# A change to a kernel

A Trainium2 kernel in raw Bass. Each change is traced through the code before it is run; then its result is given, and at the end why.

## The inputs

From the reference program:

~~~python
kernel_name = 'mk_gnn_preln_d1_gnn_r32_c66ab1'
~~~

The reference program's inputs, by name, type and shape:

~~~text
x: float32 [3125, 128]
src: int32 [53125]
dst: int32 [53125]
edge_attr_10: float32 [53125, 10]
edge_attr_4: float32 [53125, 4]
node_vec1: float32 [3125, 1]
L0_gnn_W_sc0: float32 [32, 32]
L0_gnn_W_sc1: float32 [32, 32]
L0_gnn_W_l10: float32 [32, 32]
L0_gnn_W_l11: float32 [32, 32]
L0_gnn_W_l20: float32 [64, 32]
L0_gnn_W_l21: float32 [64, 32]
L0_gnn_W_fc1: float32 [10, 100]
L0_gnn_W_fc2: float32 [100, 128]
~~~

## The kernel

This version passes the check below.

~~~python
import math
from contextlib import ExitStack
import concourse.bass as bass
from concourse import mybir
P = 128
NODES, FEAT, MUL = 3125, 128, 32
EDGES, BASIS, HID = 53125, 10, 100
CHUNKS = -(-NODES // P)
NP = CHUNKS * P
TQ = 4
QE = TQ * P
QUADS = -(-EDGES // QE)
BODY = 8
SLOTS = 8
EARLY = 4
TURNS = QUADS // BODY
TILES = QUADS * TQ
LEAD = 3
SLOTS_C = CHUNKS + LEAD
FLUSH_AT = (1, 4)
LAST_FLUSHED = 2 * TURNS - LEAD
WIN = 42
NK = 4
AHEAD = 7
AGG_CUTS = (0, 24, 50, 76)
LN_EPS = 1e-5
STD_AT = 3
WARM = 12
ROUND_UP = 0.51
assert QUADS % BODY == 0 and SLOTS == BODY and EARLY < AHEAD < SLOTS
C_SELF = math.sin(math.pi / 8) / math.sqrt(MUL)
C_AGG = (math.cos(math.pi / 8) / math.sqrt(2 * MUL) / math.sqrt(16.0)
         / math.sqrt(HID) / math.sqrt(MUL))
C_DOT = C_AGG / math.sqrt(3.0)
C_FC1 = 1.0 / math.sqrt(BASIS)
BATCHES = [(0, 4), (4, 8), (12, 13)]
GROUPS = [(c, min(4, CHUNKS - c)) for c in range(0, CHUNKS, 4)]
COLS = CHUNKS + EARLY * TQ
COL_BATCHES = BATCHES + [(CHUNKS + q * TQ, TQ) for q in range(EARLY)]
COL_GROUPS = GROUPS + [(CHUNKS + q * TQ, TQ) for q in range(EARLY)]
BATCH_OF = [next(i for i, (b, m) in enumerate(COL_BATCHES) if b <= c < b + m) for c, _ in COL_GROUPS]
W_IN, W_SELF, W_AGG, W_DOT = 0, 128, 256, 384
W_COLS = W_DOT + 3 * 64
C_IDENT, C_IOTA = 0, 128
C_DUE = C_IOTA + WIN
C_NODE_W = C_DUE + QUADS
C_ATTR = C_NODE_W + W_COLS
C_FC2 = C_ATTR + SLOTS_C
C_COLS = C_FC2 + P
def edge_conv_program(nc, x, consts, fc1_w, src_idx, dst_tiles, dst_quads,
                      edge_at, lengths, y_table, out):
    f32, i32 = mybir.dt.float32, mybir.dt.int32
    ALU = mybir.AluOpType
    ACT = mybir.ActivationFunctionType
    AX = mybir.AxisListType
    ctx = ExitStack()
    with ctx:
        def sb(name, shape, dt=f32):
            return ctx.enter_context(nc.sbuf_tensor(name, shape, dt))
        def pb(name):
            return ctx.enter_context(nc.psum_tensor(name, [P, 512], f32))
        def sem(name):
            return ctx.enter_context(nc.semaphore(name))
        out_sb = sb("out_sb", [P, SLOTS_C, FEAT])
        x_sb = out_sb[:, LEAD:, :]
        c_sb = sb("c_sb", [P, C_COLS])
        w_sb = c_sb[:, C_NODE_W:C_NODE_W + W_COLS]
        attr_all = c_sb[:, C_ATTR:C_ATTR + SLOTS_C]
        attr_sb = attr_all[:, LEAD:]
        fc2_sb = c_sb[0:HID, C_FC2:C_FC2 + P]
        stats = sb("stats", [P, COLS, 6])
        m_neg = sb("m_neg", [P, COLS])
        m_diff = sb("m_diff", [P, COLS])
        v_sum = sb("v_sum", [P, COLS])
        m_sq = sb("m_sq", [P, COLS])
        var = sb("var", [P, COLS])
        std = sb("std", [P, COLS])
        rstd = sb("rstd", [P, COLS])
        y_scale = sb("y_scale", [P, COLS])
        xn = sb("xn", [P, CHUNKS, FEAT])
        h_t = sb("h_t", [P, CHUNKS, P])
        y_sb = xn
        ones = sb("ones", [P, P])
        fc1_sb = sb("fc1_sb", [BODY * BASIS, BODY, HID])
        len_sb = sb("len_sb", [BODY * BASIS, (TURNS + 1) * QE])
        idx_sb = sb("idx_sb", [P, TILES + AHEAD * TQ], i32)
        idx_now = sb("idx_now", [P, SLOTS, TQ], i32)
        dst_sb = sb("dst_sb", [P, TILES + TQ], i32)
        dst_rel = sb("dst_rel", [P, TILES + TQ])
        ea_sb = sb("ea_sb", [P, TILES + TQ, NK])
        dq_sb = sb("dq_sb", [QUADS, QE], i32)
        q_min = sb("q_min", [QUADS, 1])
        q_max = sb("q_max", [QUADS, 1])
        q_span = sb("q_span", [QUADS, 1])
        diag = sb("diag", [QUADS, 2, QUADS])
        base_row = sb("base_row", [1, 1 + QUADS], i32)
        span_top = sb("span_top", [P, 1])
        rounds_sb = sb("rounds_sb", [P, 1], i32)
        slack = sb("slack", [P, QUADS])
        slack_min = sb("slack_min", [P, 1])
        one_round = sb("one_round", [P, 1])
        complete = sb("complete", [P, 1])
        again = sb("again", [P, 2], i32)
        h_sb = sb("h_sb", [HID, 2, QE])
        y_src = sb("y_src", [P, SLOTS, TQ, FEAT + 1])
        prod = sb("prod", [P, 2, TQ, 2, FEAT])
        sel = sb("sel", [P, 2, TQ, NK, WIN])
        agg = sb("agg", [P, NK, SLOTS_C * P])
        blank = sb("blank", [P, 1, 1])
        stage_sb = sb("stage_sb", [P, NK, P])
        fc1_ps = [pb(f"fc1_ps{i}") for i in range(2)]
        w_ps = [pb(f"w_ps{i}") for i in range(2)]
        agg_ps = [pb(f"agg_ps{i}") for i in range(2)]
        win_ps = pb("win_ps")
        flush_ps = pb("flush_ps")
        y_ps = w_ps + agg_ps
        self_ps = [flush_ps, agg_ps[1]]
        s_x = [sem(f"s_x{i}") for i in range(len(BATCHES))]
        s_const = sem("s_const")
        s_fc = sem("s_fc")
        s_idx = sem("s_idx")
        s_dst = sem("s_dst")
        s_dq = sem("s_dq")
        s_ea = sem("s_ea")
        s_len = sem("s_len")
        s_ones = sem("s_ones")
        s_zero = sem("s_zero")
        s_chain = sem("s_chain")
        s_diag = sem("s_diag")
        s_win = sem("s_win")
        s_rounds = sem("s_rounds")
        s_mean = sem("s_mean")
        s_var = sem("s_var")
        s_std = sem("s_std")
        s_warm = sem("s_warm")
        s_xn = sem("s_xn")
        s_xt = sem("s_xt")
        s_ht = sem("s_ht")
        s_y = sem("s_y")
        s_ysb = sem("s_ysb")
        s_table = sem("s_table")
        s_self = sem("s_self")
        s_skip = sem("s_skip")
        s_wscaled = sem("s_wscaled")
        idx_staged = sem("idx_staged")
        y_free = sem("y_free")
        quads_begun = sem("quads_begun")
        gathered = [sem(f"gathered{j}") for j in range(SLOTS)]
        fc1_done = sem("fc1_done")
        silu_done = sem("silu_done")
        fc2_done = sem("fc2_done")
        sel_done = sem("sel_done")
        prod_a_done = sem("prod_a_done")
        prod_b_done = sem("prod_b_done")
        agg_done = sem("agg_done")
        summed = sem("summed")
        moved = sem("moved")
        s_blank = sem("s_blank")
        s_again = sem("s_again")
        staged = sem("staged")
        stages = sem("stages")
        cleared = sem("cleared")
        mapped = sem("mapped")
        flushed = sem("flushed")
        s_out = sem("s_out")
        all_stored = sem("all_stored")
        ident = c_sb[:, C_IDENT:C_IDENT + P]
        iota = c_sb[:, C_IOTA:C_IOTA + WIN]
        x_rows = x[:, 0:FEAT].rearrange("(c p) f -> p c f", p=P)
        y_early = y_src[:, 0:EARLY, :, :].rearrange("p q t f -> p (q t) f")
        def columns(chunks, c, n):
            if c < CHUNKS:
                return chunks[:, c:c + n, :]
            return y_early[:, c - CHUNKS:c - CHUNKS + n, 0:FEAT]
        y_rows = y_table.rearrange("(c p) f -> p c f", p=P)
        out_rows = out.rearrange("(c p) f -> p c f", p=P)
        def last_chunks(c):
            return nc.s_assert_within(
                c, LEAD, SLOTS_C - 1,
                skip_runtime_bounds_check_because="first + count is SLOTS_C, as both come from one flag")
        def clear_agg(engine, part):
            cuts = [c * P // 4 for c in AGG_CUTS] + [SLOTS_C * P]
            where = agg[:, :, cuts[part]:cuts[part + 1]]
            if part < 2:
                engine.memset(where, 0.0).then_inc(s_zero, 1)
            else:
                engine.memzero(where).then_inc(s_zero, 1)
        block = ctx.enter_context(nc.Block())
        @block.sync
        def _(sp):
            def load_x(i):
                c, n = BATCHES[i]
                sp.dma_start(x_sb[:, c:c + n, :], x_rows[:, c:c + n, :]).then_inc(s_x[i], 16)
            sp.sem_inc(s_out, 16)
            sp.dma_start(idx_sb[:, :], src_idx).then_inc(s_idx, 16)
            load_x(0)
            sp.dma_start(c_sb[:, :], consts).then_inc(s_const, 16)
            load_x(1)
            load_x(2)
            sp.dma_start(dq_sb[:, :], dst_quads).then_inc(s_dq, 16)
            sp.dma_start(dst_sb[:, :], dst_tiles).then_inc(s_dst, 16)
            sp.dma_start(fc1_sb[:, :, :], fc1_w).then_inc(s_fc, 16)
            sp.dma_start(ea_sb[:, :, :], edge_at).then_inc(s_ea, 16)
            sp.dma_start(len_sb[:, :], lengths).then_inc(s_len, 16)
            for g, (c, n) in enumerate(GROUPS):
                sp.wait_ge(s_ysb, g + 1)
                sp.dma_start(y_rows[:, c:c + n, :], y_sb[:, c:c + n, :]).then_inc(s_table, 16)
            sp.wait_ge(s_again, 2)
            rounds = nc.sync.value_load(rounds_sb[0:1, 0:1], min_val=1, max_val=NP)
            first = nc.sync.value_load(again[0:1, 0:1], min_val=LEAD, max_val=LEAD + LAST_FLUSHED)
            count = nc.sync.value_load(again[0:1, 1:2], min_val=CHUNKS - LAST_FLUSHED, max_val=CHUNKS)
            with nc.sync.Fori(0, rounds) as r:
                with nc.sync.Fori(0, TURNS) as b:
                    turn = r * TURNS + b
                    sp.wait_ge(flushed, turn * 2 + 3)
                    sp.wait_ge(s_out, turn * 16 + 16)
                    sp.dma_start(out_rows[:, bass.ds(b * 2, 2), :],
                                 out_sb[:, bass.ds(b * 2, 2), :]).then_inc(s_out, 16)
            stores = rounds * TURNS + 1
            with nc.sync.Fori(0, count) as k:
                sp.wait_ge(flushed, rounds * (TURNS * 2) + k + 2)
                sp.wait_ge(s_out, stores * 16 + k * 16)
                c = last_chunks(first + k)
                sp.dma_start(out_rows[:, bass.ds(c, 1), :],
                             out_sb[:, bass.ds(c, 1), :]).then_inc(s_out, 16)
            sp.wait_ge(s_out, stores * 16 + count * 16)
            sp.sem_inc(all_stored, 1)
        @block.gpsimd
        def _(pool):
            nc.gpsimd.memset(blank[:, :, :], 0.0).then_inc(s_blank, 1)
            clear_agg(nc.gpsimd, 0)
            pool.wait_ge(s_idx, 16)
            for q in range(EARLY):
                for t in range(TQ):
                    pool.indirect_dma_start(
                        y_src[:, q, t, :], None, x[:, :],
                        bass.IndirectOffsetOnAxis(idx_sb[:, q * TQ + t:q * TQ + t + 1], 0),
                    ).then_inc(gathered[q], 16)
            nc.gpsimd.memset(out_sb[:, 0:LEAD, :], 0.0).then_inc(s_blank, 1)
            def gather(j, step):
                pool.wait_ge(idx_staged, step + 1)
                pool.wait_ge(y_free, step + 1)
                pool.sem_inc(quads_begun, 1)
                slot = (j + EARLY) % SLOTS
                for t in range(TQ):
                    pool.indirect_dma_start(
                        y_src[:, slot, t, 0:FEAT], None, y_table[:, :],
                        bass.IndirectOffsetOnAxis(idx_now[:, slot, t:t + 1], 0),
                    ).then_inc(gathered[slot], 16)
            pool.wait_ge(s_rounds, 1)
            rounds = nc.gpsimd.value_load(rounds_sb[0:1, 0:1], min_val=1, max_val=NP)
            pool.wait_ge(s_table, 16 * len(GROUPS))
            with nc.gpsimd.Fori(1, rounds * TURNS) as b:
                for j in range(BODY):
                    gather(j, b * BODY + j)
            for j in range(BODY - EARLY):
                gather(j, rounds * QUADS + j)
        @block.scalar
        def _(act):
            nc.scalar.preload_act_table(ACT.Sqrt)
            clear_agg(nc.scalar, 2)
            def stage(q_col, slot):
                nc.scalar.copy(idx_now[:, slot, :], idx_sb[:, q_col]).then_inc(idx_staged, 1)
            act.wait_ge(s_idx, 16)
            act.sem_inc(idx_staged, BODY)
            for q in range(EARLY, AHEAD):
                stage(slice(q * TQ, (q + 1) * TQ), q)
            def centre(g):
                c, n = COL_GROUPS[g]
                act.wait_ge(s_mean, BATCH_OF[g] + 1)
                for k in range(c, c + n):
                    nc.scalar.activation(columns(xn, k, 1), columns(x_sb, k, 1), ACT.Identity,
                                         bias=m_neg[:, k:k + 1], scale=2.0).then_inc(s_xn, 1)
            def relu(g):
                c, n = COL_GROUPS[g]
                act.wait_ge(s_xt, g + 1)
                nc.scalar.activation(columns(h_t, c, n),
                                     fc1_ps[g % 2][:, 0:n * P].rearrange("p (n f) -> p n f", f=P),
                                     ACT.Relu).then_inc(s_ht, 1)
            def deviations(c, n, count):
                act.wait_ge(s_var, count)
                nc.scalar.activation(std[:, c:c + n], var[:, c:c + n], ACT.Sqrt).then_inc(s_std, 1)
            for g in range(len(COL_GROUPS) + 1):
                if g < len(COL_GROUPS):
                    centre(g)
                if g == STD_AT:
                    deviations(0, CHUNKS, 1)
                if g >= 1:
                    relu(g - 1)
            deviations(CHUNKS, EARLY * TQ, 2)
            def silu(i):
                nc.scalar.activation(h_sb[:, i, :], fc1_ps[i][0:HID, :], ACT.Silu,
                                     scale=C_FC1).then_inc(silu_done, 1)
            act.wait_ge(fc1_done, 1)
            silu(0)
            clear_agg(nc.scalar, 3)
            act.wait_ge(s_rounds, 1)
            rounds = nc.scalar.value_load(rounds_sb[0:1, 0:1], min_val=1, max_val=NP)
            with nc.scalar.Fori(0, rounds) as r:
                with nc.scalar.Fori(0, TURNS) as b:
                    for j in range(BODY):
                        step = r * QUADS + b * BODY + j
                        act.wait_ge(fc1_done, step + 2)
                        silu((j + 1) % 2)
                        act.wait_ge(y_free, step + BODY + AHEAD + 1 - EARLY)
                        stage(bass.ds((b * BODY + j + AHEAD) * TQ, TQ), (j + AHEAD) % SLOTS)
        @block.vector
        def _(dve):
            links = [0]
            def link(ins):
                links[0] += 1
                ins.then_inc(s_chain, 1)
                dve.wait_ge(s_chain, links[0])
            def statistics(i):
                c, n = COL_BATCHES[i]
                if c < CHUNKS:
                    dve.wait_ge(s_x[i], 16)
                else:
                    dve.wait_ge(gathered[(c - CHUNKS) // TQ], 16 * TQ)
                for k in range(c, c + n):
                    last = nc.vector.bn_stats(stats[:, k, :], columns(x_sb, k, 1).rearrange("p o f -> p (o f)"))
                link(last)
                nc.vector.scalar_tensor_tensor(m_neg[:, c:c + n], stats[:, c:c + n, 1], -1.0,
                                               stats[:, c:c + n, 4], ALU.mult,
                                               ALU.subtract).then_inc(s_mean, 1)
            def variances(c, n):
                cs = slice(c, c + n)
                m0, v0, m1, v1 = (stats[:, cs, k] for k in (1, 2, 4, 5))
                nc.vector.tensor_tensor(v_sum[:, cs], v0, v1, ALU.add)
                link(nc.vector.tensor_tensor(m_diff[:, cs], m0, m1, ALU.subtract))
                nc.vector.tensor_scalar(v_sum[:, cs], v_sum[:, cs], 1.0 / FEAT, LN_EPS, ALU.mult, ALU.add)
                link(nc.vector.scalar_tensor_tensor(m_sq[:, cs], m_diff[:, cs], 0.25, m_diff[:, cs],
                                                    ALU.mult, ALU.mult))
                nc.vector.tensor_tensor(var[:, cs], m_sq[:, cs], v_sum[:, cs], ALU.add).then_inc(s_var, 1)
            def scales(c, n, attr_of, count):
                cs = slice(c, c + n)
                dve.wait_ge(s_std, count)
                link(nc.vector.reciprocal(rstd[:, cs], std[:, cs]))
                link(nc.vector.scalar_tensor_tensor(y_scale[:, cs], rstd[:, cs], 0.5, attr_of,
                                                    ALU.mult, ALU.mult))
            def table(g):
                c, n = COL_GROUPS[g]
                dve.wait_ge(s_y, g + 1)
                nc.vector.tensor_tensor(
                    columns(y_sb, c, n), y_ps[g % 4][:, 0:n * P].rearrange("p (c f) -> p c f", f=FEAT),
                    y_scale[:, c:c + n].unsqueeze(2).to_broadcast([P, n, FEAT]), ALU.mult).then_inc(s_ysb, 1)
            nc.vector.memset(ones[:, :], 1.0).then_inc(s_ones, 1)
            clear_agg(nc.vector, 1)
            dve.sem_inc(y_free, BODY + SLOTS - EARLY)
            dve.sem_inc(summed, 1)
            nb, ng = len(BATCHES), len(GROUPS)
            for i in range(nb):
                statistics(i)
            variances(0, CHUNKS)
            dve.wait_ge(s_const, 16)
            nc.vector.tensor_scalar(w_sb[:, W_SELF:W_AGG], w_sb[:, W_SELF:W_AGG], C_SELF, None,
                                    ALU.mult).then_inc(s_wscaled, 1)
            dve.wait_ge(s_dq, 16)
            nc.vector.tensor_reduce(q_min[:, :], dq_sb[:, :], AX.X, ALU.min)
            link(nc.vector.tensor_reduce(q_max[:, :], dq_sb[:, :], AX.X, ALU.max))
            link(nc.vector.tensor_tensor(q_span[:, :], q_max[:, :], q_min[:, :], ALU.subtract))
            for a, ends in enumerate((q_min, q_span)):
                last = nc.vector.tensor_scalar(diag[:, a, :], ident[0:QUADS, 0:QUADS], ends[:, 0:1], None,
                                               ALU.mult)
            last.then_inc(s_diag, 1)
            scales(0, CHUNKS, attr_sb, 1)
            statistics(nb)
            table(0)
            table(1)
            table(2)
            statistics(nb + 1)
            for g in range(3, ng):
                table(g)
            dve.wait_ge(s_win, 1)
            nc.vector.memset(base_row[:, 0:1], 0)
            nc.vector.tensor_scalar(base_row[:, 1:], win_ps[0:1, 0:QUADS], float(LEAD * P), None, ALU.add)
            nc.vector.tensor_tensor(slack[:, :], win_ps[:, 0:QUADS], c_sb[:, C_DUE:C_DUE + QUADS],
                                    ALU.subtract)
            link(nc.vector.tensor_reduce(span_top[:, :], win_ps[:, QUADS:2 * QUADS], AX.X, ALU.max))
            nc.vector.tensor_scalar(rounds_sb[:, :], span_top[:, :], 1.0 / WIN, ROUND_UP,
                                    ALU.mult, ALU.add).then_inc(s_rounds, 1)
            nc.vector.tensor_scalar(one_round[:, :], span_top[:, :], float(WIN), float(LAST_FLUSHED),
                                    ALU.is_lt, ALU.mult)
            link(nc.vector.tensor_reduce(slack_min[:, :], slack[:, :], AX.X, ALU.min))
            link(nc.vector.scalar_tensor_tensor(complete[:, :], slack_min[:, :], 0.0, one_round[:, :],
                                                ALU.is_ge, ALU.mult))
            nc.vector.tensor_scalar(again[:, 0:1], complete[:, :], float(LEAD), None,
                                    ALU.add).then_inc(s_again, 1)
            nc.vector.tensor_scalar(again[:, 1:2], complete[:, :], -1.0, float(CHUNKS), ALU.mult,
                                    ALU.add).then_inc(s_again, 1)
            dve.wait_ge(s_rounds, 1)
            dve.wait_ge(s_again, 2)
            rounds = nc.vector.value_load(rounds_sb[0:1, 0:1], min_val=1, max_val=NP)
            first = nc.vector.value_load(again[0:1, 0:1], min_val=LEAD, max_val=LEAD + LAST_FLUSHED)
            count = nc.vector.value_load(again[0:1, 1:2], min_val=CHUNKS - LAST_FLUSHED, max_val=CHUNKS)
            for q in range(2, EARLY):
                statistics(nb + q)
            variances(CHUNKS, EARLY * TQ)
            dve.wait_ge(s_dst, 16)
            nc.vector.tensor_tensor(
                dst_rel[:, 0:TILES].rearrange("p (q t) -> p q t", t=TQ),
                dst_sb[:, 0:TILES].rearrange("p (q t) -> p q t", t=TQ),
                win_ps[:, 0:QUADS].unsqueeze(2).to_broadcast([P, QUADS, TQ]), ALU.subtract)
            link(nc.vector.tensor_tensor(dst_rel[:, TILES:], dst_sb[:, TILES:],
                                         win_ps[:, 0:1].to_broadcast([P, TQ]), ALU.subtract))
            link(nc.vector.tensor_scalar(dst_rel[:, TILES:], dst_rel[:, TILES:], float(WIN), None,
                                         ALU.subtract))
            nc.vector.tensor_scalar(w_sb[:, W_AGG:W_DOT], w_sb[:, W_AGG:W_DOT], C_AGG, None, ALU.mult)
            for lo, hi, scale in ((0, 32, C_AGG), (32, 64, C_DOT), (64, 128, C_DOT)):
                last = nc.vector.tensor_scalar(w_sb[lo:hi, W_DOT:], w_sb[lo:hi, W_DOT:], scale, None,
                                               ALU.mult)
            last.then_inc(s_wscaled, 1)
            def build_sel(col, i):
                for t in range(TQ):
                    last = nc.vector.scalar_tensor_tensor(
                        sel[:, i, t, :, :],
                        iota.unsqueeze(1).to_broadcast([P, NK, WIN]),
                        dst_rel[:, bass.ds(col + t, 1)],
                        ea_sb[:, bass.ds(col + t, 1), :].rearrange("p o k -> p (o k)").unsqueeze(2)
                        .to_broadcast([P, NK, WIN]),
                        ALU.is_equal, ALU.mult)
                last.then_inc(sel_done, 1)
            dve.wait_ge(s_ea, 16)
            build_sel(0, 0)
            scales(CHUNKS, EARLY * TQ, y_early[:, :, FEAT], 2)
            for q in range(EARLY):
                table(ng + q)
            for g, (c, n) in enumerate(GROUPS):
                dve.wait_ge(s_self, g + 1)
                ps = self_ps[g % 2]
                for k in range(n):
                    last = nc.vector.scalar_tensor_tensor(
                        x_sb[:, c + k, :], ps[:, k * P:(k + 1) * P], y_scale[:, c + k:c + k + 1],
                        x_sb[:, c + k, :], ALU.mult, ALU.add)
                last.then_inc(s_skip, 1)
            dve.wait_ge(s_skip, len(GROUPS))
            nc.vector.memset(agg_ps[1][:, 0:NK * WIN], 0.0).then_inc(agg_done, 1)
            dve.wait_ge(s_zero, 4)
            dve.wait_ge(s_ysb, ng + EARLY)
            def add_sums(base, i, step):
                dve.wait_ge(agg_done, step + 1)
                dve.wait_ge(summed, step + 1)
                here = agg[:, :, bass.ds(base, WIN)]
                nc.vector.tensor_tensor(
                    here, here, agg_ps[i][:, 0:NK * WIN].rearrange("p (k n) -> p k n", k=NK),
                    ALU.add).then_inc(summed, 1)
            def stage(c, n, adds):
                dve.wait_ge(mapped, n)
                dve.wait_ge(summed, adds)
                dve.sem_inc(stages, 1)
                nc.vector.tensor_copy(stage_sb[:, :, :], agg[:, :, bass.ds(c * P, P)]).then_inc(staged, 1)
                dve.wait_ge(staged, n)
                dve.sem_inc(stages, 1)
                nc.vector.tensor_copy(agg[:, :, bass.ds(c * P, P)],
                                      blank[:, :, :].to_broadcast([P, NK, P])).then_inc(cleared, 1)
                dve.wait_ge(cleared, n)
            def to_output(c, n, turn):
                dve.wait_ge(mapped, n + 1)
                dve.wait_ge(flushed, n)
                dve.wait_ge(s_out, turn * 16 + 16)
                nc.vector.scalar_tensor_tensor(
                    out_sb[:, bass.ds(c, 1), :].rearrange("p o f -> p (o f)"), flush_ps[:, 0:P],
                    attr_all[:, bass.ds(c, 1)], out_sb[:, bass.ds(c, 1), :].rearrange("p o f -> p (o f)"),
                    ALU.mult, ALU.add).then_inc(flushed, 1)
            dve.sem_inc(mapped, 1)
            dve.sem_inc(flushed, 1)
            dve.wait_ge(s_blank, 2)
            with nc.vector.Fori(0, rounds) as r:
                with nc.vector.Fori(0, TURNS) as b:
                    turn = r * TURNS + b
                    for j in range(BODY):
                        i = j % 2
                        quad = b * BODY + j
                        step = r * QUADS + quad
                        base = nc.vector.value_load(base_row[0:1, bass.ds(quad, 1)],
                                                    min_val=0, max_val=SLOTS_C * P - WIN)
                        dve.wait_ge(fc2_done, step + 1)
                        dve.wait_ge(gathered[j], turn * (16 * TQ) + 16 * TQ)
                        w = w_ps[i][:, :].rearrange("p (t k u) -> p t k u", t=TQ, k=4)
                        y = y_src[:, j, :, 0:FEAT].rearrange("p t (k u) -> p t k u", k=4)
                        pr = prod[:, i, :, :, :].rearrange("p t a (k u) -> p t a k u", k=4)
                        nc.vector.tensor_tensor(
                            pr[:, :, :, 0, :], w[:, :, 0:2, :],
                            y[:, :, 0:1, :].to_broadcast([P, TQ, 2, MUL]), ALU.mult)
                        nc.vector.tensor_tensor(
                            pr[:, :, 0, 1:4, :], w[:, :, 2:3, :].to_broadcast([P, TQ, 3, MUL]),
                            y[:, :, 1:4, :], ALU.mult).then_inc(prod_a_done, 1)
                        nc.vector.tensor_tensor(
                            pr[:, :, 1, 1:4, :], w[:, :, 3:4, :].to_broadcast([P, TQ, 3, MUL]),
                            y[:, :, 1:4, :], ALU.mult).then_inc(prod_b_done, 1)
                        add_sums(base, 1 - i, step)
                        build_sel((quad + 1) * TQ, (j + 1) % 2)
                        dve.wait_ge(prod_b_done, step + 1)
                        dve.sem_inc(y_free, 1)
                        for k, at in enumerate(FLUSH_AT):
                            n = turn * 2 + k + 1
                            if j == at:
                                stage(b * 2 + k, n, step + 2)
                            if j == at + 2:
                                to_output(b * 2 + k, n, turn)
                dve.wait_ge(sel_done, (r + 1) * QUADS + 1)
                nc.vector.tensor_scalar(dst_rel[:, :], dst_rel[:, :], float(WIN), None,
                                        ALU.subtract).then_inc(moved, 1)
                nc.vector.tensor_copy(base_row[:, 0:1], base_row[:, QUADS:]).then_inc(moved, 1)
                dve.wait_ge(moved, r * 3 + 2)
                nc.vector.tensor_scalar(base_row[:, 1:], base_row[:, 1:], float(WIN), float(SLOTS_C * P - WIN),
                                        ALU.add, ALU.min).then_inc(moved, 1)
                dve.wait_ge(moved, r * 3 + 3)
            base = nc.vector.value_load(base_row[0:1, 0:1], min_val=0, max_val=SLOTS_C * P - WIN)
            add_sums(base, (QUADS - 1) % 2, rounds * QUADS)
            with nc.vector.Fori(0, count) as k:
                n = rounds * (TURNS * 2) + k + 1
                c = last_chunks(first + k)
                stage(c, n, rounds * QUADS + 2)
                to_output(c, n, rounds * TURNS)
        @block.tensor
        def _(pe):
            pe.wait_ge(s_ones, 1)
            for _ in range(WARM):
                last = nc.tensor.matmul(win_ps[:, 0:P], ones[:, :], ones[:, :], start=True, stop=True)
            last.then_inc(s_warm, 1)
            pe.wait_ge(s_const, 16)
            ng = len(COL_GROUPS)
            for g in range(ng + 1):
                if g < ng:
                    c, n = COL_GROUPS[g]
                    if g >= 2:
                        pe.wait_ge(s_ht, g - 1)
                    for k in range(n):
                        pe.wait_ge(s_xn, c + k + 1)
                        last = nc.tensor.transpose(fc1_ps[g % 2][:, k * P:(k + 1) * P],
                                                   columns(xn, c + k, 1).rearrange("p o f -> p (o f)"),
                                                   ident)
                    last.then_inc(s_xt, 1)
                if g:
                    c, n = COL_GROUPS[g - 1]
                    pe.wait_ge(s_ht, g)
                    if g >= 5:
                        pe.wait_ge(s_ysb, g - 4)
                    for k in range(n):
                        last = nc.tensor.matmul(y_ps[(g - 1) % 4][:, k * P:(k + 1) * P],
                                                columns(h_t, c + k, 1).rearrange("p o f -> p (o f)"),
                                                w_sb[:, W_IN:W_IN + P], start=True, stop=True)
                    last.then_inc(s_y, 1)
                if g == len(GROUPS):
                    pe.wait_ge(s_diag, 1)
                    pe.wait_ge(s_warm, 1)
                    nc.tensor.matmul(win_ps[:, 0:2 * QUADS], ones[0:QUADS, :],
                                     diag[:, :, :].rearrange("q a n -> q (a n)"),
                                     start=True, stop=True).then_inc(s_win, 1)
            def fc1(col, group, i):
                nc.tensor.matmul(fc1_ps[i][0:HID, :], fc1_sb[:, group, :], len_sb[:, col],
                                 start=True, stop=True).then_inc(fc1_done, 1)
            def fc2(i):
                for t in range(TQ):
                    last = nc.tensor.matmul(w_ps[i][:, t * P:(t + 1) * P], h_sb[:, i, t * P:(t + 1) * P],
                                            fc2_sb[:, :], start=True, stop=True)
                last.then_inc(fc2_done, 1)
            pe.wait_ge(s_wscaled, 2)
            pe.wait_ge(s_again, 2)
            rounds = nc.tensor.value_load(rounds_sb[0:1, 0:1], min_val=1, max_val=NP)
            count = nc.tensor.value_load(again[0:1, 1:2], min_val=CHUNKS - LAST_FLUSHED, max_val=CHUNKS)
            pe.wait_ge(s_wscaled, 1)
            ng = len(GROUPS)
            for g, (c, n) in enumerate(GROUPS):
                if g == 1:
                    pe.wait_ge(s_ysb, ng + 1)
                if g >= 2:
                    pe.wait_ge(s_skip, g - 1)
                ps = self_ps[g % 2]
                for k in range(n):
                    last = nc.tensor.matmul(ps[:, k * P:(k + 1) * P], h_t[:, c + k, :],
                                            w_sb[:, W_SELF:W_SELF + P], start=True, stop=True)
                last.then_inc(s_self, 1)
                if g == 0:
                    pe.wait_ge(s_fc, 16)
                    pe.wait_ge(s_len, 16)
                    pe.wait_ge(s_ht, ng + EARLY)
                    fc1(slice(0, QE), 0, 0)
                    fc1(slice(0, QE), 1, 1)
                if g == 1:
                    pe.wait_ge(s_ysb, ng + EARLY)
                    pe.wait_ge(silu_done, 1)
                    fc2(0)
            pe.wait_ge(s_skip, ng)
            def linear(n):
                pe.wait_ge(staged, n)
                pe.wait_ge(flushed, n)
                o = flush_ps[:, 0:P]
                nc.tensor.matmul(o, stage_sb[:, 0, :], w_sb[:, W_AGG:W_AGG + P], start=True, stop=False)
                for d in range(3):
                    cols = o.rearrange("p (k u) -> p k u", k=4)[:, 0:d + 2:d + 1, :]
                    wd = w_sb[:, W_DOT + 64 * d:W_DOT + 64 * (d + 1)].rearrange("p (k u) -> p k u", k=2)
                    last = nc.tensor.matmul(cols, stage_sb[:, 1 + d, :], wd, start=False, stop=(d == 2))
                last.then_inc(mapped, 1)
            with nc.tensor.Fori(0, rounds) as r:
                with nc.tensor.Fori(0, TURNS) as b:
                    for j in range(BODY):
                        i = j % 2
                        step = r * QUADS + b * BODY + j
                        pe.wait_ge(silu_done, step + 2)
                        fc2((j + 1) % 2)
                        fc1(bass.ds((b + (j + 2) // BODY) * QE, QE), (j + 2) % BODY, i)
                        pe.wait_ge(sel_done, step + 1)
                        pe.wait_ge(prod_a_done, step + 1)
                        for t in range(TQ):
                            nc.tensor.matmul(agg_ps[i][:, 0:WIN], prod[:, i, t, 0, :], sel[:, i, t, 0, :],
                                             start=(t == 0), stop=(t == TQ - 1))
                        pe.wait_ge(prod_b_done, step + 1)
                        for t in range(TQ):
                            last = nc.tensor.matmul(agg_ps[i][:, WIN:NK * WIN], prod[:, i, t, 1, :],
                                                    sel[:, i, t, 1:NK, :].rearrange("p k n -> p (k n)"),
                                                    start=(t == 0), stop=(t == TQ - 1))
                        last.then_inc(agg_done, 1)
                        for k, at in enumerate(FLUSH_AT):
                            if j == at + 1:
                                linear((r * TURNS + b) * 2 + k + 1)
            with nc.tensor.Fori(0, count) as k:
                linear(rounds * (TURNS * 2) + k + 1)
def kernel(x, src, dst, edge_attr_10, edge_attr_4, node_vec1, L0_gnn_W_sc0, L0_gnn_W_sc1,
           L0_gnn_W_l10, L0_gnn_W_l11, L0_gnn_W_l20, L0_gnn_W_l21, L0_gnn_W_fc1, L0_gnn_W_fc2):
    import numpy as np
    import concourse.bacc as bacc
    from concourse.bass_utils import run_bass_kernel_spmd
    f = np.float32
    def by_direction(a):
        v = a[:, MUL:].reshape(-1, MUL, 3).transpose(0, 2, 1).reshape(-1, 3 * MUL)
        return np.concatenate([a[:, :MUL], v], axis=1)
    def padded(a, rows):
        o = np.zeros((rows,) + a.shape[1:], a.dtype)
        o[:a.shape[0]] = a
        return o
    def blocks(w0, w1):
        o = np.zeros((FEAT, FEAT), f)
        for k, w in enumerate((w0, w1, w1, w1)):
            o[k * MUL:(k + 1) * MUL, k * MUL:(k + 1) * MUL] = w
        return o
    x, src, dst = np.asarray(x), np.asarray(src), np.asarray(dst)
    ea, lens = np.asarray(edge_attr_4), np.asarray(edge_attr_10)
    w20, w21 = np.asarray(L0_gnn_W_l20), np.asarray(L0_gnn_W_l21)
    E = QUADS * QE
    consts = np.zeros((P, C_COLS), f)
    node_w = consts[:, C_NODE_W:C_NODE_W + W_COLS]
    node_w[:, W_IN:W_IN + P] = blocks(L0_gnn_W_l10, L0_gnn_W_l11)
    node_w[:, W_SELF:W_SELF + P] = blocks(L0_gnn_W_sc0, L0_gnn_W_sc1)
    node_w[:, W_AGG:W_AGG + P] = blocks(w20[:MUL], w21[MUL:])
    for d in range(3):
        c = W_DOT + 64 * d
        node_w[MUL * (d + 1):MUL * (d + 2), c:c + MUL] = w20[MUL:]
        node_w[:MUL, c + MUL:c + 2 * MUL] = w21[:MUL]
    consts[:, C_ATTR + LEAD:C_ATTR + SLOTS_C] = padded(np.asarray(node_vec1), NP).reshape(CHUNKS, P).T
    consts[:HID, C_FC2:C_FC2 + P] = L0_gnn_W_fc2
    consts[:, C_IDENT:C_IDENT + P] = np.eye(P, dtype=f)
    consts[:, C_IOTA:C_IOTA + WIN] = np.arange(WIN, dtype=f)
    for turn in range(TURNS):
        for k, at in enumerate(FLUSH_AT):
            consts[:, C_DUE + turn * BODY + at:C_DUE + QUADS] = max(0, (turn * 2 + k + 1 - LEAD) * P)
    fc1_w = np.zeros((BODY, BASIS, BODY, HID), f)
    for j in range(BODY):
        fc1_w[j, :, j] = L0_gnn_W_fc1
    def tiles(a, extra):
        t = a.reshape((TILES, P) + a.shape[1:])
        t = t.transpose((1, 0) + tuple(range(2, t.ndim)))
        return np.concatenate([t, t[:, :extra]], axis=1)
    src_p = padded(src, E)
    dst_p = np.concatenate([dst, np.repeat(dst[-1:], E - EDGES)])
    len_p = padded(lens, E).reshape(TURNS, BODY, QE, BASIS).transpose(1, 3, 0, 2).reshape(
        BODY * BASIS, TURNS * QE)
    arrays = {
        "x": np.concatenate([by_direction(padded(x, NP)), padded(np.asarray(node_vec1), NP)], axis=1),
        "consts": consts,
        "fc1_w": fc1_w.reshape(BODY * BASIS, BODY, HID),
        "src_idx": tiles(src_p, AHEAD * TQ),
        "dst_tiles": tiles(dst_p, TQ),
        "dst_quads": dst_p.reshape(QUADS, QE),
        "edge_at": tiles(padded(ea, E), TQ),
        "lengths": np.concatenate([len_p, len_p[:, :QE]], axis=1),
    }
    arrays = {f"{k}_dram": np.ascontiguousarray(a) for k, a in arrays.items()}
    nc = bacc.Bacc("TRN2", target_bir_lowering=False, num_devices=1)
    args = [nc.dram_tensor(k, a.shape, mybir.dt.from_np(a.dtype), kind="ExternalInput").ap()
            for k, a in arrays.items()]
    y_table = nc.dram_tensor("y_table", (NP, FEAT), mybir.dt.float32, kind="Internal").ap()
    out = nc.dram_tensor("out_dram", (SLOTS_C * P, FEAT), mybir.dt.float32, kind="ExternalOutput").ap()
    edge_conv_program(nc, *args, y_table, out)
    o = run_bass_kernel_spmd(nc, [arrays], core_ids=[0]).results[0]["out_dram"][LEAD * P:LEAD * P + NODES]
    v = o[:, MUL:].reshape(NODES, 3, MUL).transpose(0, 2, 1).reshape(NODES, 3 * MUL)
    return np.concatenate([o[:, :MUL], v], axis=1)
~~~

## The check

Each version is built for the chip and then run in the instruction-level simulator with its race detector on. The run must end, and the outputs must be finite and agree with the reference within bounds. A version can fail by a data race, a semaphore race, a deadlock, NaN or inf, wrong values, a read of memory that it has not written, or a refusal by the build. The simulator fills memory that was never written with NaN and refuses most reads of bytes that still belong to an earlier tile.

## Change 1, to the kernel above

~~~diff
--- before.py
+++ after.py
@@ -24,6 +24,7 @@
 AHEAD = 7
 AGG_CUTS = (0, 24, 50, 76)
 LN_EPS = 1e-5
+LEN_CUTS = (0, 2, 6, 10)
 STD_AT = 3
 WARM = 12
 ROUND_UP = 0.51
@@ -41,10 +42,11 @@
 BATCH_OF = [next(i for i, (b, m) in enumerate(COL_BATCHES) if b <= c < b + m) for c, _ in COL_GROUPS]
 W_IN, W_SELF, W_AGG, W_DOT = 0, 128, 256, 384
 W_COLS = W_DOT + 3 * 64
-C_IDENT, C_IOTA = 0, 128
+C_IDENT, C_NODE_W = 0, 128
+C_FIRST = C_NODE_W + W_SELF
+C_IOTA = C_NODE_W + W_COLS
 C_DUE = C_IOTA + WIN
-C_NODE_W = C_DUE + QUADS
-C_ATTR = C_NODE_W + W_COLS
+C_ATTR = C_DUE + QUADS
 C_FC2 = C_ATTR + SLOTS_C
 C_COLS = C_FC2 + P
 def edge_conv_program(nc, x, consts, fc1_w, src_idx, dst_tiles, dst_quads,
@@ -116,6 +118,7 @@
         y_ps = w_ps + agg_ps
         self_ps = [flush_ps, agg_ps[1]]
         s_x = [sem(f"s_x{i}") for i in range(len(BATCHES))]
+        s_first = sem("s_first")
         s_const = sem("s_const")
         s_fc = sem("s_fc")
         s_idx = sem("s_idx")
@@ -191,20 +194,26 @@
             def load_x(i):
                 c, n = BATCHES[i]
                 sp.dma_start(x_sb[:, c:c + n, :], x_rows[:, c:c + n, :]).then_inc(s_x[i], 16)
+            def load_lengths(i):
+                cols = slice(LEN_CUTS[i] * QE, (LEN_CUTS + (TURNS + 1,))[i + 1] * QE)
+                sp.dma_start(len_sb[:, cols], lengths[:, cols]).then_inc(s_len, 16)
             sp.sem_inc(s_out, 16)
             sp.dma_start(idx_sb[:, :], src_idx).then_inc(s_idx, 16)
             load_x(0)
-            sp.dma_start(c_sb[:, :], consts).then_inc(s_const, 16)
+            sp.dma_start(c_sb[:, 0:C_FIRST], consts[:, 0:C_FIRST]).then_inc(s_first, 16)
             load_x(1)
             load_x(2)
+            sp.dma_start(c_sb[:, C_FIRST:], consts[:, C_FIRST:]).then_inc(s_const, 16)
             sp.dma_start(dq_sb[:, :], dst_quads).then_inc(s_dq, 16)
             sp.dma_start(dst_sb[:, :], dst_tiles).then_inc(s_dst, 16)
             sp.dma_start(fc1_sb[:, :, :], fc1_w).then_inc(s_fc, 16)
-            sp.dma_start(ea_sb[:, :, :], edge_at).then_inc(s_ea, 16)
-            sp.dma_start(len_sb[:, :], lengths).then_inc(s_len, 16)
+            load_lengths(0)
             for g, (c, n) in enumerate(GROUPS):
                 sp.wait_ge(s_ysb, g + 1)
                 sp.dma_start(y_rows[:, c:c + n, :], y_sb[:, c:c + n, :]).then_inc(s_table, 16)
+            sp.dma_start(ea_sb[:, :, :], edge_at).then_inc(s_ea, 16)
+            for i in range(1, len(LEN_CUTS)):
+                load_lengths(i)
             sp.wait_ge(s_again, 2)
             rounds = nc.sync.value_load(rounds_sb[0:1, 0:1], min_val=1, max_val=NP)
             first = nc.sync.value_load(again[0:1, 0:1], min_val=LEAD, max_val=LEAD + LAST_FLUSHED)
@@ -280,13 +289,16 @@
             def deviations(c, n, count):
                 act.wait_ge(s_var, count)
                 nc.scalar.activation(std[:, c:c + n], var[:, c:c + n], ACT.Sqrt).then_inc(s_std, 1)
-            for g in range(len(COL_GROUPS) + 1):
-                if g < len(COL_GROUPS):
-                    centre(g)
+            for g in range(len(GROUPS)):
+                centre(g)
                 if g == STD_AT:
                     deviations(0, CHUNKS, 1)
                 if g >= 1:
                     relu(g - 1)
+            relu(len(GROUPS) - 1)
+            for g in range(len(GROUPS), len(COL_GROUPS)):
+                centre(g)
+                relu(g)
             deviations(CHUNKS, EARLY * TQ, 2)
             def silu(i):
                 nc.scalar.activation(h_sb[:, i, :], fc1_ps[i][0:HID, :], ACT.Silu,
@@ -364,12 +376,13 @@
                                                ALU.mult)
             last.then_inc(s_diag, 1)
             scales(0, CHUNKS, attr_sb, 1)
-            statistics(nb)
             table(0)
             table(1)
-            table(2)
+            statistics(nb)
+            for g in range(2, ng - 2):
+                table(g)
             statistics(nb + 1)
-            for g in range(3, ng):
+            for g in range(ng - 2, ng):
                 table(g)
             dve.wait_ge(s_win, 1)
             nc.vector.memset(base_row[:, 0:1], 0)
@@ -519,35 +532,40 @@
             for _ in range(WARM):
                 last = nc.tensor.matmul(win_ps[:, 0:P], ones[:, :], ones[:, :], start=True, stop=True)
             last.then_inc(s_warm, 1)
-            pe.wait_ge(s_const, 16)
+            pe.wait_ge(s_first, 16)
             ng = len(COL_GROUPS)
-            for g in range(ng + 1):
-                if g < ng:
-                    c, n = COL_GROUPS[g]
-                    if g >= 2:
-                        pe.wait_ge(s_ht, g - 1)
-                    for k in range(n):
-                        pe.wait_ge(s_xn, c + k + 1)
-                        last = nc.tensor.transpose(fc1_ps[g % 2][:, k * P:(k + 1) * P],
-                                                   columns(xn, c + k, 1).rearrange("p o f -> p (o f)"),
-                                                   ident)
-                    last.then_inc(s_xt, 1)
+            def transposes(g):
+                c, n = COL_GROUPS[g]
+                if g >= 2:
+                    pe.wait_ge(s_ht, g - 1)
+                for k in range(n):
+                    pe.wait_ge(s_xn, c + k + 1)
+                    last = nc.tensor.transpose(fc1_ps[g % 2][:, k * P:(k + 1) * P],
+                                               columns(xn, c + k, 1).rearrange("p o f -> p (o f)"), ident)
+                last.then_inc(s_xt, 1)
+            def maps(g):
+                c, n = COL_GROUPS[g]
+                pe.wait_ge(s_ht, g + 1)
+                if g >= 4:
+                    pe.wait_ge(s_ysb, g - 3)
+                for k in range(n):
+                    last = nc.tensor.matmul(y_ps[g % 4][:, k * P:(k + 1) * P],
+                                            columns(h_t, c + k, 1).rearrange("p o f -> p (o f)"),
+                                            w_sb[:, W_IN:W_IN + P], start=True, stop=True)
+                last.then_inc(s_y, 1)
+            for g in range(len(GROUPS)):
+                transposes(g)
                 if g:
-                    c, n = COL_GROUPS[g - 1]
-                    pe.wait_ge(s_ht, g)
-                    if g >= 5:
-                        pe.wait_ge(s_ysb, g - 4)
-                    for k in range(n):
-                        last = nc.tensor.matmul(y_ps[(g - 1) % 4][:, k * P:(k + 1) * P],
-                                                columns(h_t, c + k, 1).rearrange("p o f -> p (o f)"),
-                                                w_sb[:, W_IN:W_IN + P], start=True, stop=True)
-                    last.then_inc(s_y, 1)
-                if g == len(GROUPS):
-                    pe.wait_ge(s_diag, 1)
-                    pe.wait_ge(s_warm, 1)
-                    nc.tensor.matmul(win_ps[:, 0:2 * QUADS], ones[0:QUADS, :],
-                                     diag[:, :, :].rearrange("q a n -> q (a n)"),
-                                     start=True, stop=True).then_inc(s_win, 1)
+                    maps(g - 1)
+            maps(len(GROUPS) - 1)
+            pe.wait_ge(s_diag, 1)
+            pe.wait_ge(s_warm, 1)
+            nc.tensor.matmul(win_ps[:, 0:2 * QUADS], ones[0:QUADS, :],
+                             diag[:, :, :].rearrange("q a n -> q (a n)"),
+                             start=True, stop=True).then_inc(s_win, 1)
+            for g in range(len(GROUPS), ng):
+                transposes(g)
+                maps(g)
             def fc1(col, group, i):
                 nc.tensor.matmul(fc1_ps[i][0:HID, :], fc1_sb[:, group, :], len_sb[:, col],
                                  start=True, stop=True).then_inc(fc1_done, 1)
@@ -593,6 +611,7 @@
                     wd = w_sb[:, W_DOT + 64 * d:W_DOT + 64 * (d + 1)].rearrange("p (k u) -> p k u", k=2)
                     last = nc.tensor.matmul(cols, stage_sb[:, 1 + d, :], wd, start=False, stop=(d == 2))
                 last.then_inc(mapped, 1)
+            pe.wait_ge(s_len, 16 * len(LEN_CUTS))
             with nc.tensor.Fori(0, rounds) as r:
                 with nc.tensor.Fori(0, TURNS) as b:
                     for j in range(BODY):
~~~

### Trace

Step 1. The hunks, in order.
- `LEN_CUTS` is added. With QUADS = ceil(53125/512) = 104 and TURNS = 13, the cuts are 0–2, 2–6, 6–10 and 10–14 blocks of QE columns.
- The constant layout changes: ident 0–127, node weights from 128, `C_FIRST` = 256, then iota, due, attr, fc2.
- A semaphore `s_first` is added.
- SP: `consts` is split into two DMAs (`s_first`, `s_const`), the second after `load_x(2)`. `lengths` is split into four DMAs on `s_len`, the last three after the table stores. `edge_at` also moves there.
- ACT: `relu(6)` now precedes `centre(7)`, and the early groups alternate centre and relu.
- DVE: `statistics(nb)` and `statistics(nb + 1)` move among the tables.
- PE: `s_const` becomes `s_first`; the loop becomes `transposes` and `maps`, with the win matmul after `maps(6)` and before `transposes(7)`.
- PE: a wait on `s_len` for 64 is added before the edge loop.

Step 2. Column ranges of the split constants. Both DMAs together cover 0 to C_COLS. The first holds ident (0–127) and W_IN (128–255). The second holds W_SELF onward, iota, due, attr and fc2. The host fills by the same names, so the values land where they are read. No column is lost.

Step 3. Who reads each part, and after which wait?
- PE transposes read `ident` and maps read W_IN after `pe.wait_ge(s_first, 16)`. Closed.
- DVE scales W_SELF after `dve.wait_ge(s_const, 16)`; attr, iota and due are read later on the same engine. Closed.
- PE reads fc2 and W_SELF after `pe.wait_ge(s_wscaled, 2)`, which DVE raises after its `s_const` wait. Closed.
- DVE also reads ident: `nc.vector.tensor_scalar(diag[:, a, :], ident[0:QUADS, 0:QUADS], ends[:, 0:1], ...)`. Those columns, 0–103, now belong to the DMA that raises `s_first`. Does DVE wait for it?

Step 4. The DVE waits before diag are listed: `s_x[0..2]`, its own `s_chain`, `s_const` at 16, and `s_dq` at 16. None is `s_first`. Is there a path through another engine? PE is the only waiter on `s_first`, and the DVE wait for `s_y` in `table(0)`, which depends on PE's transposes, comes after diag. `s_std` in `scales` comes from ACT, also after diag. The semaphores `s_x`, `s_const` and `s_dq` come from SP DMAs, and SP issues them without waiting for `s_first`.

So the only remaining link is that the first-constants DMA was issued earlier on the SP queue. The Trainium skill's DMA page says that two DMAs through the same queue are not ordered in completion, and that only the completion semaphore orders a dependent access. The full count on `s_const` tells of the second DMA's data alone. The write of `c_sb[:, 0:256]` and the DVE read of `ident` are therefore unordered on every schedule. Before the change one DMA carried both, and `s_const` covered this read. This is a finding: a data race on SBUF.

Step 5. The `s_len` counts. PE waits `pe.wait_ge(s_len, 16)` and then runs `fc1(slice(0, QE), 0, 0)` and the same for group 1, both reading columns 0–511, inside cut 0. Can other increments meet 16? SP issues `load_lengths(0)`, then seven stores gated by `s_ysb` 1 to 7, then `edge_at`, then cuts 1, 2 and 3, each adding 16 to the same semaphore. SP never waits for `s_len`, and none of the `s_ysb` waits depends on cut 0 having landed.

PE reaches its wait after `s_again`, which DVE raises after table(6). The later cuts are issued after table(6) as well, so they may be in flight when PE waits. The DMA page warns of exactly this: a wait for 16 can be filled by pieces of several DMAs. This is a second finding, a semaphore race. It is met later than diag.

Step 6. The later length columns. The in-loop `fc1` reads up to block 13 after `pe.wait_ge(s_len, 16 * len(LEN_CUTS))`, 64 in all, the total of four DMAs. That wait closes the loop's reads.

Step 7. Deadlock over the new order, by hand. ng = 7 for GROUPS, and the early groups are 7 to 10.
- Trip 0: ACT centres chunks 0–3 on `s_mean` 1; PE transposes, ACT relu(0), PE `maps(0)`.
- Middle, g = 4: `maps(4)` needs `s_ysb` 1, table(0). g = 6: `maps(6)` needs `s_ysb` 3, table(2), which follows `statistics(nb)`; that needs `gathered[0]` at 64, which hangs only on `s_idx`.
- The win matmul needs `s_diag`, raised before any table, and DVE waits for `s_win` only after table(6), whose `s_y` 7 precedes the matmul on PE.
- Group 7: `s_mean` 4 comes from `statistics(nb)`; `maps(7)` needs `s_ysb` 4, table(3).
- Last, group 10: `s_mean` 7 comes from `statistics(nb + 3)` after `s_win`; `maps(10)` needs `s_ysb` 7, table(6). No cycle appears.

Step 8. PSUM reuse. `transposes(g)` waits `s_ht` g-1, so relu(g-2) has left `fc1_ps[g % 2]`. `maps(g)` waits `s_ysb` g-3, so table(g-4) has left its bank. The conditions equal the old ones, those of `maps` shifted by one index. The in-place early columns go centre, transpose, relu, map, table, each step behind `s_xn`, `s_xt`, `s_ht` or `s_y`.

Step 9. `edge_at` later: DVE's `dve.wait_ge(s_ea, 16)` comes after table(6), and SP needs only `s_ysb` 7 to issue it. There is no cycle. SP's own wait for `s_again` follows the issues, and DVE raises `s_again` without needing `s_ea` or `s_len`.

Step 10. Weighing. The unordered ident read stands on every schedule and comes early, in the prologue; the intermediate `s_len` wait comes later. If the first DMA happened to be late, diag could also carry NaN, but the missing order itself is the first thing a race detector meets. The doubt is whether the detector treats two DMAs of one queue as ordered. The forecast is a data race on `c_sb` columns 0–103 between the first-constants DMA and the DVE diag instruction.

Verdict before the run: it fails with a data race (chance of passing: 13 in 100).

### Result

The version failed with a semaphore race.

~~~text
SemaphoreRace: PE (I-1936) waits for semaphore $110 s_len >= 16, which can be met by SP (I-62) (incremented it to 16) and also by SP (I-80) (incremented it to 64): on hardware the wait may pass after either.
~~~

## Trying a fix

Step 5 found this: SP (I-62) is cut 0 reaching 16, and SP (I-80), reaching 64, is a later cut, against PE (I-1936). Cut 0 needs its own semaphore. The unordered ident read of step 4 is mended too, by a DVE wait for `s_first`.

~~~diff
--- before.py
+++ after.py
@@ -126,4 +126,5 @@
         s_dq = sem("s_dq")
         s_ea = sem("s_ea")
+        s_len_first = sem("s_len_first")
         s_len = sem("s_len")
         s_ones = sem("s_ones")
@@ -197,5 +198,5 @@
             def load_lengths(i):
                 cols = slice(LEN_CUTS[i] * QE, (LEN_CUTS + (TURNS + 1,))[i + 1] * QE)
-                sp.dma_start(len_sb[:, cols], lengths[:, cols]).then_inc(s_len, 16)
+                sp.dma_start(len_sb[:, cols], lengths[:, cols]).then_inc(s_len if i else s_len_first, 16)
             sp.sem_inc(s_out, 16)
             sp.dma_start(idx_sb[:, :], src_idx).then_inc(s_idx, 16)
@@ -368,4 +369,5 @@
             nc.vector.tensor_scalar(w_sb[:, W_SELF:W_AGG], w_sb[:, W_SELF:W_AGG], C_SELF, None,
                                     ALU.mult).then_inc(s_wscaled, 1)
+            dve.wait_ge(s_first, 16)
             dve.wait_ge(s_dq, 16)
             nc.vector.tensor_reduce(q_min[:, :], dq_sb[:, :], AX.X, ALU.min)
@@ -593,5 +595,5 @@
                 if g == 0:
                     pe.wait_ge(s_fc, 16)
-                    pe.wait_ge(s_len, 16)
+                    pe.wait_ge(s_len_first, 16)
                     pe.wait_ge(s_ht, ng + EARLY)
                     fc1(slice(0, QE), 0, 0)
@@ -612,5 +614,5 @@
                     last = nc.tensor.matmul(cols, stage_sb[:, 1 + d, :], wd, start=False, stop=(d == 2))
                 last.then_inc(mapped, 1)
-            pe.wait_ge(s_len, 16 * len(LEN_CUTS))
+            pe.wait_ge(s_len, 16 * (len(LEN_CUTS) - 1))
             with nc.tensor.Fori(0, rounds) as r:
                 with nc.tensor.Fori(0, TURNS) as b:
~~~

Cut 0 alone now meets the wait for 16, and the other three cuts total the 48 that PE awaits before the loop, so each wait has one meaning. DVE waits for `s_first` before diag; SP issues that DMA unconditionally, so no cycle arises. The new risks are the changed count and one more semaphore, both small. A fault in the reordered prologue that the message hid is the main doubt. Chance of passing: 90 in 100.

The patched version passed the check.

The pass confirms separate counts for cut 0 and the later cuts; the patched version was not run on a chip. The `s_len` part cures the reported fault and keeps the change's split. The added `s_first` wait, not tested alone, is redundant: "unordered ident read of step 4" is false, since `s_const` at 16 already follows that data.

## Why change 1 failed

The Trainium skill's DMA page decides the case: an intermediate count does not tell which bytes have landed, and two DMAs in flight on one semaphore can fill each other's count. In the passing kernel a single DMA on `s_len` made 16 its total. A run on the chip could read stale lengths while part of cut 0 has not landed; how often was not measured.

The trace in hindsight. Step 5 found the reported wait and its reason; step 10 ranked it below the finding of step 4, which was wrong. Step 4 said the `c_sb` write and the `ident` read are "unordered on every schedule", since the full count on `s_const` "tells of the second DMA's data alone".

The DMA page adds that a semaphore increment is a strongly ordered write, landing after every earlier write from that SDMA engine. Both constant transfers span 128 partitions, so by its rule for k each uses 16 engines, in ring order on SP's queue. A full `s_const` then follows the first transfer's data on each of them. The printed shapes showed this before the run. Step 10 repeats the error: the read does not stand unordered "on every schedule", and a late first DMA could not put NaN in diag, because `s_const` could not reach 16 before its data had landed.

The run of the failing version reported the semaphore race and no data race on `c_sb`. The patched version waits for `s_first` before diag, so its pass does not test the read without that wait. For a DMA that depends on an earlier one, the page still advises a wait on the first DMA's own semaphore.

The other counts in steps 2, 6, 7 and 8 hold.

To carry over. When one DMA is split into several on one semaphore, check every wait below the new total: unless each later piece is issued only after that wait, or after the increments that the wait counts have arrived, either the wait has to be raised to the total or the pieces it waits for need their own semaphore. Before calling an access unordered after an earlier DMA of the same queue, work out how many engines each DMA uses and apply the strongly ordered increment.
